# A change to a kernel

A Trainium2 kernel in raw Bass. Each change is traced through the code before it is run; then its result is given, and at the end why.

## The inputs

From the reference program:

~~~python
kernel_name = 'mk_prb_d1_jaxref_r4_6372e9'
_drawn_inputs = setup_inputs
def setup_inputs(seed: int=0):
    np.random.seed(seed)
    _w = jnp.asarray
    def _L0_attn_setup():
        import jax, jax.numpy as jnp
        import numpy as np
        EMBED_DIM = 256
        NUM_HEADS = 16
        HEAD_DIM = EMBED_DIM // NUM_HEADS
        NUM_FEATS = 64
        YAT_EPS = 0.1
        BATCH = 4
        SEQ = 1024
        def _spherical_features(x, projection):
            x_norm = x / (jnp.linalg.norm(x, axis=-1, keepdims=True) + 1e-08)
            proj = jnp.einsum('bhsd,hfd->bhsf', x_norm, projection)
            return jax.nn.relu(proj) + YAT_EPS
        key = jax.random.key(seed)
        ks = jax.random.split(key, 6)
        s = 1.0 / np.sqrt(EMBED_DIM)
        return {'x': jax.random.normal(ks[0], (BATCH, SEQ, EMBED_DIM), jnp.float32), 'Wq': jax.random.normal(ks[1], (EMBED_DIM, EMBED_DIM), jnp.float32) * s, 'bq': jnp.zeros((EMBED_DIM,), jnp.float32), 'Wk': jax.random.normal(ks[2], (EMBED_DIM, EMBED_DIM), jnp.float32) * s, 'bk': jnp.zeros((EMBED_DIM,), jnp.float32), 'Wv': jax.random.normal(ks[3], (EMBED_DIM, EMBED_DIM), jnp.float32) * s, 'bv': jnp.zeros((EMBED_DIM,), jnp.float32), 'Wo': jax.random.normal(ks[4], (EMBED_DIM, EMBED_DIM), jnp.float32) * s, 'bo': jnp.zeros((EMBED_DIM,), jnp.float32), 'projection': jax.random.normal(ks[5], (NUM_HEADS, NUM_FEATS, HEAD_DIM), jnp.float32)}
    _L0_attn_in = _L0_attn_setup()
    def _L0_ffn_setup():
        import jax, jax.numpy as jnp
        import numpy as np
        NUM_EXPERTS = 8
        TOP_K = 2
        CAP_RATIO = 1.25
        INIT_STD = 0.02
        key = jax.random.key(seed)
        k1, k2, k3, k4 = jax.random.split(key, 4)
        B, T, H, F = (4, 512, 256, 1024)
        x = jax.random.normal(k1, (B, T, H), jnp.float32)
        router_w = jax.random.normal(k2, (NUM_EXPERTS, H), jnp.float32) * INIT_STD
        w1 = jax.random.normal(k3, (NUM_EXPERTS, H, F), jnp.float32) * INIT_STD
        w2 = jax.random.normal(k4, (NUM_EXPERTS, F, H), jnp.float32) * INIT_STD
        return {'x': x, 'router_w': router_w, 'w1': w1, 'w2': w2}
    _L0_ffn_in = _L0_ffn_setup()
    _d = {'L0_attn_x': _L0_attn_in['x'], 'L0_attn_Wq': _L0_attn_in['Wq'], 'L0_attn_bq': _L0_attn_in['bq'], 'L0_attn_Wk': _L0_attn_in['Wk'], 'L0_attn_bk': _L0_attn_in['bk'], 'L0_attn_Wv': _L0_attn_in['Wv'], 'L0_attn_bv': _L0_attn_in['bv'], 'L0_attn_Wo': _L0_attn_in['Wo'], 'L0_attn_bo': _L0_attn_in['bo'], 'L0_attn_projection': _L0_attn_in['projection'], 'L0_ffn_router_w': _L0_ffn_in['router_w'], 'L0_ffn_w1': _L0_ffn_in['w1'], 'L0_ffn_w2': _L0_ffn_in['w2']}
    _x0 = _d['L0_attn_x']
    _d['L0_attn_x'] = jax.random.normal(jax.random.fold_in(jax.random.key(seed), 1), (8, 1024, 256), dtype=_x0.dtype)
    del _x0
    return _d
def setup_inputs(seed=0):
    import zlib
    import numpy as np
    out = dict(_drawn_inputs(seed))
    spreads = {'L0_attn_bq': (0.0, 0.8),
     'L0_attn_bk': (0.0, 0.8),
     'L0_attn_bv': (0.0, 0.1),
     'L0_attn_bo': (0.0, 0.1)}
    factors = {'L0_attn_Wq': 5.889, 'L0_attn_Wk': 5.289, 'L0_attn_Wv': 2.89, 'L0_attn_projection': 8.0}
    for name, (base, spread) in spreads.items():
        noise = np.random.default_rng([zlib.crc32(name.encode()), seed]).standard_normal(out[name].shape)
        drawn = base * np.exp(spread * noise) if base else spread * noise
        out[name] = jnp.asarray(drawn.astype(out[name].dtype))
    for name, factor in factors.items():
        out[name] = (out[name] * factor).astype(out[name].dtype)
    return out
~~~

## The kernel

This version passes the check below. Parts that the changes do not touch are left out, as marked.

~~~python
from contextlib import ExitStack
import concourse.bass as bass
from concourse import mybir
P = 128
B, S, D = 8, 1024, 256
H, HD, F = 16, 16, 64
E, TOPK, FF = 8, 2, 1024
N = B * S
CAP = int(1.25 * N * TOPK / E) + 1
NT = S // P
HT = NT // 2
HS = HT * P
KC = D // P
PAIRS = H // 2
# ... lines 15 to 19 left out
TRASH = E * RROWS
DUMP = TRASH + TS
# ... lines 22 to 28 stand in the diff
assert LASTG >= 5 and NG > 2
W_SCALE = 16.0
R_SCALE = 256.0
# ... lines 32 to 34 left out
MAGIC = 1597463007.0
# ... lines 36 to 40 left out
LANES = ((0, 1), (2, 3))
def prep(*names):
# ... lines 43 to 57 stand in the diff
def reader(name):
    return "act" if name in ACT_READS else "dve"
def reads(use, b):
    same = [u for u in (PREP if use[0] == "prep" else TAIL) if reader(u[1]) == reader(use[1])]
    return b * len(same) + same.index(use) + 1
# ... lines 63 to 72 stand in the diff
    def start(self, eng, b):
        self.eng, self.base, self.n = eng, b * self.per, 0
    def step(self, ins):
        self.n += 1
        ins.then_inc(self.sem, 1)
# ... lines 78 to 84 left out
def moe_attention(nc, x, Wq, bq, Wk, bk, Wv, bv, Wo, bo, proj_t, router_t, w1, w2, out):
    xrows = x.rearrange("b s d -> (b s) d")
    orows = out.rearrange("b s d -> (b s) d")
    xs = nc.dram_tensor("xn_split", [N + P, 2 * D], F16, kind="Internal").ap()
    meta = nc.dram_tensor("slot_table", [META_ROWS, 2], I32, kind="Internal").ap()
    wsplit = nc.dram_tensor("experts_split", [E, P, 4, 2, 1024], F16, kind="Internal").ap()
    with ExitStack() as ctx:
        def sb(name, shape, dt):
            return ctx.enter_context(nc.sbuf_tensor(name, shape, dt))
# ... lines 94 to 100 stand in the diff
        wo_hl = sb("wo_hl", [P, 2, KC, D], F16)
# ... lines 102 to 122 left out
        area = sb("area", [P, AREA // 4], F32)
        cursor = [EXPERT // 2]
        def view(shape, dt):
# ... lines 126 to 135 left out
            if len(shape) > 1:
# ... lines 137 to 148 stand in the diff
        rk_near = view([2, KC, 512], F32)
        rk_far = xg.rearrange("p a b c -> p (a b c)").bitcast(F32).rearrange("p (t m n) -> p t m n", t=2, m=KC)
        rk = [rk_near, rk_far]
        rq = view([PAIRS, 2, HS], F16)
# ... lines 153 to 170 left out
        w_raw = [view([1024], F32) for _ in range(2)]
        w_st = [view([2, 1024], F16) for _ in range(2)]
        bn = view([NT, 6], F32)
        mv = view([NT, 2], F32)
# ... lines 175 to 182 stand in the diff
        mi = view([NT, 8], U32)
# ... lines 184 to 186 left out
        rank = view([NT, E], F32)
# ... lines 188 to 213 left out
        bias_through, bias_split, bias_placed = sem("bias_through"), sem("bias_split"), sem("bias_placed")
# ... lines 215 to 227 left out
        xn_split = sem("xn_split")
        xl_split = sem("xl_split")
        resid_scales = sem("resid_scales")
        resid_ready = sem("resid_ready")
        xn_ready = sem("xn_ready")
        xs_stored = [sem(f"xs_stored{i}") for i in range(2)]
        prep_filled, attn_filled = sem("prep_filled"), sem("attn_filled")
# ... lines 235 to 243 left out
        vsum_ready = sem("vsum_ready")
# ... lines 245 to 256 left out
        o_ready, o_high = sem("o_ready"), sem("o_high")
# ... lines 258 to 264 stand in the diff
        experts_in = sem("experts_in")
# ... lines 266 to 274 left out
        def small_ap(phase, part, name, b, eng=None):
            i, before = small_use((part, name), b)
            if eng is not None and before is not None:
                use = before[0:2]
                eng.wait_ge(read[use[0], reader(use[1])], reads(use, before[2]))
            return small[i]
        def nth(part, name, b):
            return b * PER[part] + NTH[(part, name)]
        def wait_read(eng, part, name, b, wait=None):
            (wait or (lambda e, s_, v_: e.wait_ge(s_, v_)))(eng, read[part, reader(name)], reads((part, name), b))
        def x_in(b, half):
            return x_half[(2 * b + half) % HALVES]
# ... lines 287 to 290 left out
        def hold(eng, s, value):
            eng.wait_ge(s, value)
# ... lines 293 to 295 left out
        def w_load(sp, e, c):
            if c < 2:
                src = w1_rows[bass.ds(e * D + c * P, P), :]
                dst = w_raw[c % 2]
            else:
                src = w2_rows[bass.ds(e * FF + (c - 2) * 4 * P, 4 * P), :].rearrange("(c p) d -> p c d", p=P)
                dst = w_raw[c % 2].rearrange("p (c d) -> p c d", c=4)
            if c >= 2:
                hold(sp, w_lo, e * 4 + c - 1)
            sp.dma_start(dst, src).then_inc(w_in[c % 2], 16)
        def w_store(sp, e, c):
            dst = ws_rows[bass.ds(e * P, P), c, :]
            hold(sp, w_lo, e * 4 + c + 1)
            sp.dma_start(dst, w_st[c % 2].rearrange("p h n -> p (h n)")).then_inc(w_out[c % 2], 16)
        def x_load(sp, b, half):
            src = xrows[b * S + half * HS:b * S + half * HS + HS, :].rearrange("(t p) d -> p t d", p=P)
            n = 2 * b + half - HALVES
            if n >= 0:
                wait_read(sp, "attn", f"out{2 * (n % 2) + 1}", n // 2)
            if b > 0:
                sp.wait_ge(x_loaded[half], b * 16)
            sp.dma_start(x_in(b, half), src).then_inc(x_loaded[half], 16)
        def xs_store(sp, b, half):
            dst = xs[bass.ds(b * S + half * HS, HS), :].rearrange("(t p) n -> p t n", p=P)
            hold(sp, xl_split, b * 2 + half + 1)
            sp.dma_start(dst, xhl[half].rearrange("p t h n -> p t (h n)")).then_inc(xs_stored[half], 16)
        def out_store(sp, b, k):
            dst = orows[bass.ds(b * S + k * 2 * P, 2 * P), :].rearrange("(t p) d -> p t d", p=P)
            wait_read(sp, "attn", f"out{k}", b, hold)
            sp.dma_start(dst, osb[k % 2]).then_inc(out_stored[k % 2], 16)
        def sp_turn(sp, b, phase, x_next=True):
# ... lines 327 to 352 stand in the diff
                sp.wait_ge(mh_filled, (t - XT) * 4 + 4)
# ... lines 354 to 356 left out
        def _(sp):
            for half in range(2):
                x_load(sp, 0, half)
            for n, w in enumerate((Wq, Wk, Wv)):
                sp.dma_start(raw_w[:, :, n * D:(n + 1) * D], w.rearrange("(k p) n -> p k n", p=P)).then_inc(weights_loaded, 16)
            sp.dma_start(raw_w[:, :, 3 * D:], router_t.rearrange("(k p) n -> p k n", p=P)).then_inc(weights_loaded, 16)
# ... lines 363 to 390 left out
            for e in range(E):
                if e == 1:
# ... lines 393 to 395 left out
                    wait_read(sp, "attn", "out3", B - 1)
                    for n in range(2):
                        sp.wait_ge(out_stored[n], 16 * 2 * B)
                    sp.wait_ge(meta_stored, 16 * TOPK * NT * B)
# ... lines 400 to 409 left out
        def w_high(act, e, c, first=False):
# ... lines 411 to 419 stand in the diff
                act.wait_ge(qk_filled, b * QK_USES + half * 4 + n + 1)
                nc.scalar.activation(sq[:, side, m, :], big[n][:, :], ACT.Square,
                                     bias=bqk_w[:, side, m:m + 1]).then_inc(qk_squared, 1)
                nc.scalar.activation((q_hl, k_hl)[side][half][:, m, 0, :], big[n][:, :], ACT.Identity,
                                     bias=bqk_w[:, side, m:m + 1]).then_inc(qk_high, 1)
        def k_relu(act, b, g):
            for j in range(4):
                n = g * 4 + j
                act.wait_ge(feat_filled, b * FEAT_USES + n + 1)
                if j == 0 and g >= 2:
# ... lines 430 to 437 stand in the diff
        def take(act, phase, part, name, b):
            act.wait_ge(filled[part], nth(part, name, b))
            return small_ap(phase, part, name, b)
        def xn_high(act, b, half, first=False):
# ... lines 442 to 448 stand in the diff
                dst = xT[half].rearrange("p c (t q) -> p c t q", q=P)[:, :, 2 * j:2 * j + 2, :]
                nc.scalar.copy(dst, src).then_inc(prep_taken, 1)
        def v_copy(act, phase, b, t):
            nc.scalar.copy(v32[:, t, :], take(act, phase, "prep", f"v{t}", b)[:, 0:D + E]).then_inc(prep_taken, 1)
        def squares_copy(act, phase, b, half):
            nc.scalar.copy(nT, take(act, phase, "prep", f"nrm{half}", b)[:, :]).then_inc(prep_taken, 1)
        def resid_rows(act, b, half):
            act.wait_ge(resid_scales, b * 2 + 2)
# ... lines 457 to 471 stand in the diff
                src = f16(take(act, phase, "attn", f"oT{2 * half + j}", b)).rearrange("p (t c q) -> p t c q", t=2, c=4)
# ... lines 473 to 504 stand in the diff
                qk_read_half(act, b + 1, 0, 2, 4)
                v_copy(act, phase, b + 1, 0)
                v_copy(act, phase, b + 1, 1)
# ... lines 508 to 525 stand in the diff
                if not first:
                    act.wait_ge(mh_split, t * 4 + j - 3)
                nc.scalar.activation(h32[j].rearrange("p a b -> p (a b)"), big[j][:, :], ACT.Silu,
                                     scale=1.0 / R_SCALE).then_inc(mh_silu, 1)
        def y_scale(act, t, u, first):
# ... lines 531 to 534 left out
            for a in range(2):
                nc.scalar.activation(y_sb[u % 2][:, a, :], yb[:, a * D:(a + 1) * D], ACT.Copy,
                                     scale=mt[:, u % GRP, a, 1:2].bitcast(F32)).then_inc(my_read, 1)
        @block.scalar
        def _(act):
# ... lines 540 to 547 left out
            v_copy(act, "first", 0, 0)
            v_copy(act, "first", 0, 1)
            squares_copy(act, "first", 0, 0)
# ... lines 551 to 561 stand in the diff
            act_turn(act, B - 1, "tail")
            wait_read(act, "attn", "out3", B - 1)
            for n in range(2):
                act.wait_ge(out_stored[n], 16 * 2 * B)
# ... lines 566 to 576 left out
        def qk_project(pe, b, half, first):
            for n in range(4):
                t = half * 4 + n
                side, m = n // 2, n % 2
# ... lines 581 to 592 left out
        def x_transpose(pe, phase, b, half):
            pe.wait_ge(xl_split, b * 2 + half + 1)
            for j in range(2):
                dst = f16(small_ap(phase, "prep", f"xT{2 * half + j}", b, pe)).rearrange("p (t c q) -> p t c q", t=2, c=4)
                if j == 0:
                    pe.wait_ge(xn_split, b * 2 + half + 1)
                for tl in range(2):
                    for hl in range(2):
                        for k in range(KC):
                            mm = nc.tensor.transpose(dst[:, tl, hl * KC + k, :],
                                                     xhl[half][:, 2 * j + tl, hl, k * P:(k + 1) * P], ident16[:, :])
                mm.then_inc(prep_filled, 1)
# ... lines 605 to 610 stand in the diff
                                          w_hl[:, wl, k, 2 * D:], start=(i == 0 and k == 0), stop=(i == 2 and k == KC - 1))
            mm.then_inc(prep_filled, 1)
        def square_sums(pe, phase, b, half):
            dst = small_ap(phase, "prep", f"nrm{half}", b, pe)
            pe.wait_ge(qk_squared, b * QK_USES + half * 4 + 4)
            for g in range(4):
                mm = nc.tensor.matmul(dst[32 * g:32 * g + 32, :], hsel[:, :], sq[:, g // 2, g % 2, :], start=True, stop=True)
# ... lines 618 to 624 stand in the diff
        def k_features(pe, b, g):
            if g % 2 == 0:
                pe.wait_ge(qk_split, b * QK_USES + g // 2 * 4 + 4)
            for lanes in LANES:
# ... lines 629 to 634 left out
                for tl in range(2):
                    tok = ((2 * g + tl) % HT) * P
                    for m in range(KC):
                        c = (tl * KC + m) * P
                        for i, (kl, pl) in enumerate(PASSES):
                            for j in lanes:
                                rows_ = slice(32 * j, 32 * j + 32)
                                mm = nc.tensor.matmul(big[j][:, c:c + P], k_hl[g // 2][rows_, m, kl, tok:tok + P],
                                                      p_hl[rows_, pl, m, j * P:(j + 1) * P], start=(i == 0), stop=(i == 2))
# ... lines 644 to 657 stand in the diff
            for m in range(KC):
# ... lines 659 to 666 left out
        def q_features(pe, b, half, m):
# ... lines 668 to 681 left out
        def attend(pe, phase, b, t):
            half, tl = t // HT, t % HT
# ... lines 684 to 692 left out
        def o_transpose(pe, phase, b, half):
            for j in range(2):
                dst = f16(small_ap(phase, "attn", f"oT{2 * half + j}", b, pe)).rearrange("p (t c q) -> p t c q", t=2, c=4)
                if j == 0:
                    pe.wait_ge(o_split, b * 2 + half + 1)
                for tl in range(2):
                    for hl in range(2):
                        for m in range(KC):
                            mm = nc.tensor.transpose(dst[:, tl, hl * KC + m, :],
                                                     o_hl[:, 2 * j + tl, hl, m * P:(m + 1) * P], ident16[:, :])
                mm.then_inc(attn_filled, 1)
        def o_project(pe, phase, b, half):
            for j in range(2):
# ... lines 706 to 716 left out
                mm.then_inc(attn_filled, 1)
        def count_ranks(pe, phase, b):
            dst = small_ap(phase, "attn", "rank", b, pe)
            pe.wait_ge(masks_ready, b + 1)
            m16f = m16.rearrange("p t e -> p (t e)")
            nc.tensor.matmul(dst[:, 0:(NT + 1) * E], tri[:, :], m16f, start=True, stop=False, skip_group_check=True)
            for s in range(1, NT + 1):
                mm = nc.tensor.matmul(dst[:, s * E:(NT + 1) * E], ones16[:, :], m16f[:, 0:(NT + 1 - s) * E],
                                      start=False, stop=(s == NT), skip_group_check=True)
# ... lines 726 to 753 stand in the diff
                             start=True, stop=True).then_inc(attn_filled, 1)
            for t in range(HT - 1):
# ... lines 756 to 793 stand in the diff
            pe.wait_ge(rows_turned[t % XT], (t // XT + 1) * 32)
# ... lines 795 to 821 left out
        def _(pe):
            pe.wait_ge(pool_first, 20)
            x_transpose(pe, "first", 0, 0)
# ... lines 825 to 834 stand in the diff
                pe_turn(pe, b, "body")
            pe_turn(pe, B - 1, "tail")
            wait_read(pe, "attn", "out3", B - 1)
# ... lines 838 to 845 left out
            for g in range(1, NG - 1):
# ... lines 847 to 858 stand in the diff
            hold(pool, pool_prep, b * 2 + 1)
            nc.gpsimd.tensor_tensor(vtmp[:, 0:2, :], vtmp[:, 0:2, :], vtmp[:, 2:4, :], ALU.add).then_inc(pool_prep, 1)
            hold(pool, pool_prep, b * 2 + 2)
            nc.gpsimd.tensor_tensor(vsum[:, :, 0:HD], vtmp[:, 0, :].rearrange("p (h d) -> p h d", h=H),
                                    vtmp[:, 1, :].rearrange("p (h d) -> p h d", h=H), ALU.add).then_inc(vsum_ready, 1)
        def norm_refine(pool, b, half):
            g = nc.gpsimd
            steps = [b * 13]
            def link(ins, apart=False):
                ins.then_inc(pool_norm, 1)
# ... lines 869 to 880 left out
            g.tensor_scalar(norm[:, half], nu, 1e-8 * W_SCALE, None, ALU.add).then_inc(norm_ready, 1)
        def scatter(pool, b):
            pool.wait_ge(slots_ready, b + 1)
            for n in range(TOPK * NT):
                k, t = n // NT, n % NT
# ... lines 886 to 905 stand in the diff
        def _(pool):
# ... lines 907 to 995 left out
        def rsqrt_guess(ch, y, a, u, ready=None):
            ch.link(v.tensor_scalar(u.bitcast(I32), a.bitcast(I32), 1, None, ALU.arith_shift_right))
            ins = v.tensor_scalar(y.bitcast(I32), u.bitcast(I32), -1.0, MAGIC, ALU.mult, ALU.add)
            if ready is None:
                ch.link(ins)
            else:
                ins.then_inc(ready, 1)
# ... lines 1003 to 1008 left out
        chp, cha = Chain(dve_prep, 0), Chain(dve_attn, 0)
        def row_sums(dve, b):
            for half in range(2):
                hold(dve, x_loaded[half], (b + 1) * 16)
            for t in range(NT):
                chp.step(v.bn_stats(bn[:, t, :], x_in(b, t // HT)[:, t % HT, :]))
            chp.wait()
            for t in range(NT):
                chp.step(v.bn_aggr(mv[:, t, :], bn[:, t, :]))
# ... lines 1018 to 1034 stand in the diff
            ins.then_inc(xn_ready, 1)
# ... lines 1036 to 1041 stand in the diff
                dst = (q_hl, k_hl)[side][half]
                dve.wait_ge(qk_high, b * QK_USES + half * 4 + n + 1)
                v.scalar_tensor_tensor(dst[:, m, 1, :], big[n][:, :], bqk_w[:, side, m:m + 1], dst[:, m, 0, :],
                                       ALU.add, ALU.subtract).then_inc(qk_split, 1)
        def norms(dve, phase, b, half):
            src = drain(dve, phase, "prep", f"nrmT{half}", b)[:, :].rearrange("p (t g c) -> p t g c", t=HT, g=4)
            v.tensor_copy(nsq, src[:, :, :, 0:8]).then_inc(prep_read, 1)
            wait_read(dve, "prep", f"nrmT{half}", b)
# ... lines 1050 to 1060 left out
        def v_over_norm(dve, b, half, ch):
# ... lines 1062 to 1086 left out
        def place_read(dve, phase, b):
            src = drain(dve, phase, "attn", "rank", b)
            cha.step(v.tensor_tensor(rank, src[:, 0:NT * E].rearrange("p (t e) -> p t e", e=E),
                                     carry[:, :].unsqueeze(1).broadcast_to([P, NT, E]), ALU.add))
            cha.wait()
            v.tensor_tensor(carry[:, :], src[:, NT * E:(NT + 1) * E], carry[:, :], ALU.add).then_inc(attn_read, 1)
# ... lines 1093 to 1130 left out
        def constant_part(dve, b, half):
            wait_read(dve, "attn", "cn", b)
            if b > 0:
                dve.wait_ge(o_split, b * 2 - 1 + half)
            for t in range(HT):
                ins = v.tensor_tensor(nd[half][:, t], norm[:, half, t, 0:2, :].rearrange("p g e -> p (g e)").unsqueeze(2)
                                      .broadcast_to([P, H, HD + 1]), cn_b, ALU.mult)
                cha.step(ins)
            cha.wait()
        def attend_drain(dve, phase, b, t):
            src = drain(dve, phase, "attn", f"ab{t}", b)[:, 0:H * (HD + 1)].rearrange("p (h d) -> p h d", h=H)
            v.tensor_tensor(nd[t // HT][:, t % HT], src, nd[t // HT][:, t % HT], ALU.add).then_inc(attn_read, 1)
        def normalise(dve, b, half):
            wait_read(dve, "attn", f"ab{half * 4 + 3}", b)
            nq = norm[:, half, :, 0:2, :].rearrange("p t g e -> p t (g e)")
            cha.link(v.scalar_tensor_tensor(dn, nq, 1e-6 * P_SCALE * P_SCALE, nd[half][:, :, :, HD], ALU.mult, ALU.max))
            cha.link(v.reciprocal(dn, dn))
            ndv = nd[half].rearrange("p t h d -> p (t h) d")[:, :, 0:HD]
            v.tensor_tensor(ndv, ndv, dn.rearrange("p t h -> p (t h)").unsqueeze(2).broadcast_to([P, HT * H, HD]),
                            ALU.mult).then_inc(o_ready, 1)
        def o_low(dve, b, half):
            dve.wait_ge(o_high, b * 2 + half + 1)
            ohv = o_hl.rearrange("p t l (h d) -> p l t h d", h=H)
            v.tensor_tensor(ohv[:, 1], nd[half][:, :, :, 0:HD], ohv[:, 0], ALU.subtract).then_inc(o_split, 1)
        def out_drain(dve, phase, b, half, first):
            for j in range(2):
                k = 2 * half + j
                src = drain(dve, phase, "attn", f"out{k}", b)[:, :].rearrange("p (t d) -> p t d", t=2)
# ... lines 1159 to 1162 left out
                dve.wait_ge(resid_ready, b * 2 + half + 1)
                v.scalar_tensor_tensor(osb[k % 2], src, 1.0 / (R_SCALE * W_SCALE), x_in(b, half)[:, 2 * j:2 * j + 2, :], ALU.mult, ALU.add) \
                    .then_inc(attn_read, 1)
# ... lines 1166 to 1216 stand in the diff
            ch.start(dve, 0)
# ... lines 1218 to 1230 left out
            dve.wait_ge(vsum_ready, B)
            dve.wait_ge(vp_ready, 2 * B)
# ... lines 1233 to 1260 left out
        def _(dve):
# ... lines 1262 to 1279 left out
            for n, (c, scale) in enumerate(columns):
                ins = v.scalar_tensor_tensor(w_hl[:, 1, :, c], raw_w[:, :, c], scale, w_hl[:, 0, :, c], ALU.mult, ALU.subtract)
# ... lines 1282 to 1296 left out
            for n, (dst, src, scale) in enumerate(scaled):
                ins = v.scalar_tensor_tensor(dst[:, 1], src, scale, dst[:, 0], ALU.mult, ALU.subtract)
                if n == 0:
                    ch.step(ins)
            ins.then_inc(consts_ready, 1)
            qk_halves(dve, 0, 0)
            norms(dve, "first", 0, 0)
            v_over_norm(dve, 0, 0, chp)
            qk_halves(dve, 0, 1)
# ... lines 1306 to 1311 stand in the diff
            v.tensor_tensor(bo_hl[0:1, 1, :], bo_row, bo_hl[0:1, 0, :], ALU.subtract).then_inc(bias_split, 1)
            dve_turn(dve, 0, "body", first=True)
            for b in range(1, B - 1):
                dve_turn(dve, b, "body")
            dve_turn(dve, B - 1, "tail")
            wait_read(dve, "attn", "out3", B - 1)
# ... lines 1318 to 1321 left out
            for n in range(2):
                dve.wait_ge(out_stored[n], 16 * 2 * B)
# ... lines 1324 to 1349 left out
~~~

## The check

Each version is built for the chip and then run in the instruction-level simulator with its race detector on. The run must end, and the outputs must be finite and agree with the reference within bounds. A version can fail by a data race, a semaphore race, a deadlock, NaN or inf, wrong values, a read of memory that it has not written, or a refusal by the build. The simulator fills memory that was never written with NaN and refuses most reads of bytes that still belong to an earlier tile.

## Change 1, to the kernel above

~~~diff
--- before.py
+++ after.py
@@ -22,7 +22,7 @@
 META_ROWS = DUMP + N * TOPK
 GRP = 8
 XR = 4
-HALVES = 5
+HALVES = 6
 XT = 4
 NG = -(-MT // GRP)
 LASTG = MT - (NG - 1) * GRP
@@ -43,15 +43,17 @@
     return [("prep", n) for n in names]
 def attn(*names):
     return [("attn", n) for n in names]
-BODY = (attn("rank", "vsum", "kvT") + prep("xT0", "xT1") + attn("cn", "ab0", "ab1", "ab2", "ab3") + prep("xT2", "xT3")
-        + attn("ab4", "ab5", "ab6", "ab7") + prep("v0", "v1", "nrm0", "v2", "nrmT0", "v3") + attn("oT0", "oT1", "out0", "out1")
-        + attn("oT2", "oT3") + prep("v4", "v5") + attn("out2", "out3") + prep("v6", "nrm1", "v7", "nrmT1"))
+BODY = (attn("vsum", "kvT") + prep("xT0", "xT1") + attn("rank", "cn", "ab0", "ab1", "ab2", "ab3")
+        + prep("xT2", "xT3") + attn("ab4", "ab5", "ab6", "ab7") + prep("v0", "v1", "nrm0", "v2", "v3", "nrmT0") + attn("oT0", "oT1")
+        + attn("out0", "out1", "oT2", "oT3") + prep("nrm1", "v4", "v5", "nrmT1") + attn("out2", "out3")
+        + prep("v6", "v7"))
 PREP = [u for u in BODY if u[0] == "prep"]
 TAIL = [u for u in BODY if u[0] == "attn"]
 PER = {"prep": len(PREP), "attn": len(TAIL)}
 NTH = {use: n + 1 for part in (PREP, TAIL) for n, use in enumerate(part)}
 RANK_AT = {"body": 3, "tail": 1}
 SMALL_BANKS = 3
+SIDE = ("kvT", "cn", "nrm0", "nrmT0", "out0", "nrm1", "nrmT1")
 BIG_BANKS = 4
 ACT_READS = {"xT0", "xT1", "xT2", "xT3", "oT0", "oT1", "oT2", "oT3", "nrm0", "nrm1", "vsum", "cn"} | {f"v{t}" for t in range(NT)}
 QK_USES, FEAT_USES, QF_USES = 2 * 4, 2 * NT + 2 * PAIRS, 2 * PAIRS
@@ -63,10 +65,12 @@
 SEQ = ([(u[0], u[1], 0) for u in PREP]
        + [(u[0], u[1], b + (u[0] == "prep")) for b in range(B - 1) for u in BODY]
        + [(u[0], u[1], B - 1) for u in TAIL])
-SLOT = {use: n for n, use in enumerate(SEQ)}
+RINGS = {side: [u for u in SEQ if (u[1] in SIDE) == side] for side in (False, True)}
+SLOT = {use: n for ring in RINGS.values() for n, use in enumerate(ring)}
 def small_use(use, b):
-    n = SLOT[(use[0], use[1], b)]
-    return n % SMALL_BANKS, SEQ[n - SMALL_BANKS] if n >= SMALL_BANKS else None
+    side = use[1] in SIDE
+    n, depth = SLOT[(use[0], use[1], b)], 1 if side else SMALL_BANKS
+    return SMALL_BANKS if side else n % SMALL_BANKS, RINGS[side][n - depth] if n >= depth else None
 class Chain:
     def __init__(self, sem, per):
         self.sem, self.per = sem, per
@@ -94,7 +98,7 @@
         def sem(name):
             return ctx.enter_context(nc.semaphore(name))
         bank = [ctx.enter_context(nc.psum_tensor(f"bank{i}", [P, 512], F32)) for i in range(8)]
-        small = [bank[0], bank[1], bank[6]]
+        small = [bank[0], bank[1], bank[6], bank[7]]
         big = bank[2:6]
         kvbank = bank[7]
         w_hl = sb("w_hl", [P, 2, KC, WCOLS], F16)
@@ -137,12 +141,12 @@
                 a = a.rearrange(f"p ({' '.join(names)}) -> p {' '.join(names)}", **dict(zip(names, shape)))
             return a
         x_half = [view([HT, D], F32) for _ in range(HALVES)]
-        xn = view([HT, D], F32)
         xhl = [view([HT, 2, D], F16) for _ in range(2)]
         xT = [view([2 * KC, HS], F16) for _ in range(2)]
         q_hl = [view([KC, 2, HS], F16) for _ in range(2)]
         k_hl = [view([KC, 2, HS], F16) for _ in range(2)]
         sq = view([2, KC, HS], F32)
+        xn = sq.rearrange("p a b c -> p (a b c)").rearrange("p (h t d) -> p h t d", h=2, t=HT)
         v32 = view([NT, D + E], F32)
         vp = view([NT, H, 32], F32)
         vsum = view([H, HD + 1], F32)
@@ -175,8 +179,8 @@
         va = view([NT], F32)
         vy = view([NT], F32)
         vu = view([NT], F32)
-        grow = view([NT], F32)
-        shift = view([NT], F32)
+        grow = view([2, NT], F32)
+        shift = view([2, NT], F32)
         bo_two = view([2 * D], F16)
         r_ones = view([P], F16)
         mx = view([NT, 8], F32)
@@ -258,7 +262,7 @@
         o_split = sem("o_split")
         out_stored = [sem(f"out_stored{i}") for i in range(2)]
         w_in = [sem(f"w_in{i}") for i in range(2)]
-        w_scaled, w_hi, w_lo = sem("w_scaled"), sem("w_hi"), sem("w_lo")
+        w_hi, w_lo = sem("w_hi"), sem("w_lo")
         w_out = [sem(f"w_out{i}") for i in range(2)]
         dve_prep, dve_attn, dve_table = sem("dve_prep"), sem("dve_attn"), sem("dve_table")
         tab_ready = sem("tab_ready")
@@ -327,26 +331,24 @@
             body = phase == "body"
             if body and x_next:
                 x_load(sp, b + 2, 0)
+                x_load(sp, b + 2, 1)
             if body:
                 xs_store(sp, b + 1, 0)
+                xs_store(sp, b + 1, 1)
             w_store(sp, b, 0)
             w_load(sp, b, 2)
-            if body:
-                xs_store(sp, b + 1, 1)
             w_store(sp, b, 1)
             w_load(sp, b, 3)
-            w_store(sp, b, 2)
-            if body:
-                w_load(sp, b + 1, 0)
             out_store(sp, b, 0)
             out_store(sp, b, 1)
-            if body and x_next:
-                x_load(sp, b + 2, 1)
+            w_store(sp, b, 2)
+            if body:
+                w_load(sp, b + 1, 0)
+            w_store(sp, b, 3)
+            if body:
+                w_load(sp, b + 1, 1)
             out_store(sp, b, 2)
             out_store(sp, b, 3)
-            w_store(sp, b, 3)
-            if body:
-                w_load(sp, b + 1, 1)
         def rows_turn(sp, t):
             sp.wait_ge(rows_in[t % XR], (t // XR + 1) * 32)
             if t >= XT:
@@ -411,9 +413,7 @@
             hold(act, w_in[c % 2], (e * 2 + c // 2 + 1) * 16)
             if not (first and c < 2):
                 hold(act, w_out[c % 2], (e * 2 + c // 2) * 16)
-            nc.scalar.activation(w_raw[c % 2], w_raw[c % 2], ACT.Copy, scale=R_SCALE).then_inc(w_scaled, 1)
-            hold(act, w_scaled, e * 4 + c + 1)
-            nc.scalar.activation(w_st[c % 2][:, 0, :], w_raw[c % 2], ACT.Copy).then_inc(w_hi, 1)
+            nc.scalar.activation(w_st[c % 2][:, 0, :], w_raw[c % 2], ACT.Copy, scale=R_SCALE).then_inc(w_hi, 1)
         def qk_read_half(act, b, half, n0=0, n1=4):
             for n in range(n0, n1):
                 side, m = n // 2, n % 2
@@ -430,8 +430,8 @@
                     act.wait_ge(kv_tile_done, b * NT + 2 * (g - 1))
                 nc.scalar.activation(rk[g % 2][:, :, :, j * P:(j + 1) * P],
                                      big[j][:, :].rearrange("p (t m f) -> p t m f", t=2, m=KC), ACT.Relu).then_inc(feat_relu, 1)
-        def q_relu(act, b, half):
-            for p_ in range(PAIRS):
+        def q_relu(act, b, half, p0, p1):
+            for p_ in range(p0, p1):
                 n = 2 * NT + half * PAIRS + p_
                 act.wait_ge(feat_filled, b * FEAT_USES + n + 1)
                 nc.scalar.activation(rq[:, p_, 0, :], big[n % BIG_BANKS][:, :], ACT.Relu).then_inc(feat_relu, 1)
@@ -442,7 +442,7 @@
             if not first:
                 hold(act, xs_stored[half], b * 16)
             act.wait_ge(xn_ready, b * 2 + half + 1)
-            nc.scalar.copy(xhl[half][:, :, 0, :], xn).then_inc(xn_split, 1)
+            nc.scalar.copy(xhl[half][:, :, 0, :], xn[:, half]).then_inc(xn_split, 1)
         def xT_copy(act, phase, b, half):
             for j in range(2):
                 src = f16(take(act, phase, "prep", f"xT{2 * half + j}", b)).rearrange("p (t c q) -> p c t q", t=2, c=4)
@@ -457,15 +457,13 @@
             x_rows = x_in(b, half)
             for t in range(HT):
                 n = half * HT + t
-                ins = nc.scalar.activation(x_rows[:, t, :], x_rows[:, t, :], ACT.Identity, bias=shift[:, n:n + 1],
-                                           scale=grow[:, n:n + 1])
+                ins = nc.scalar.activation(x_rows[:, t, :], x_rows[:, t, :], ACT.Identity, bias=shift[:, b % 2, n:n + 1],
+                                           scale=grow[:, b % 2, n:n + 1])
             ins.then_inc(resid_ready, 1)
-        def last_copies(act, phase, b):
-            v_copy(act, phase, b, HT + 2)
-            squares_copy(act, phase, b, 1)
-            v_copy(act, phase, b, HT + 3)
         def o_hi(act, b, half):
             act.wait_ge(o_ready, b * 2 + half + 1)
+            if half == 1:
+                act.wait_ge(attn_filled, nth("attn", "oT1", b))
             nc.scalar.copy(o_hl.rearrange("p t l (h d) -> p l t h d", h=H)[:, 0], nd[half][:, :, :, 0:HD]).then_inc(o_high, 1)
         def oT_copy(act, phase, b, half):
             for j in range(2):
@@ -473,32 +471,30 @@
                 nc.scalar.copy(oT[:, 2 * j:2 * j + 2], src).then_inc(attn_taken, 1)
         def act_turn(act, b, phase, first=False):
             body = phase == "body"
-            k_relu(act, b, 0)
-            w_high(act, b, 0, first)
-            k_relu(act, b, 1)
+            k_relu(act, b, 2)
+            k_relu(act, b, 3)
+            if body:
+                xn_high(act, b + 1, 0)
             act.wait_ge(gate_in, b + 1)
             nc.scalar.activation(eg, dl, ACT.Exp, scale=1.0 / R_SCALE).then_inc(gate_exp, 1)
-            k_relu(act, b, 2)
-            w_high(act, b, 1, first)
-            k_relu(act, b, 3)
-            if body:
-                xn_high(act, b + 1, 0)
+            act.wait_ge(vsum_ready, b + 1)
+            q_relu(act, b, 0, 0, 4)
             nc.scalar.copy(cs_b.rearrange("p h d -> p (h d)"), take(act, phase, "attn", "vsum", b)[:, 0:H * (HD + 1)]) \
                 .then_inc(attn_taken, 1)
-            q_relu(act, b, 0)
+            if body:
+                xn_high(act, b + 1, 1)
+            q_relu(act, b, 0, 4, PAIRS)
             if body:
                 xT_copy(act, phase, b + 1, 0)
             nc.scalar.copy(cn_b.rearrange("p h d -> p (h d)"), take(act, phase, "attn", "cn", b)[:, 0:H * (HD + 1)]) \
                 .then_inc(attn_taken, 1)
-            if body:
-                xn_high(act, b + 1, 1)
-            w_high(act, b, 2)
-            if not body:
-                w_high(act, b, 3)
             act.wait_ge(attn_filled, nth("attn", f"ab{HT - 1}", b))
-            q_relu(act, b, 1)
+            q_relu(act, b, 1, 0, PAIRS)
             if body:
                 xT_copy(act, phase, b + 1, 1)
+            w_high(act, b, 0, first)
+            w_high(act, b, 1, first)
+            if body:
                 qk_read_half(act, b + 1, 0, 0, 2)
             o_hi(act, b, 0)
             if body:
@@ -508,18 +504,26 @@
                 squares_copy(act, phase, b + 1, 0)
                 v_copy(act, phase, b + 1, 2)
                 v_copy(act, phase, b + 1, 3)
+            o_hi(act, b, 1)
             oT_copy(act, phase, b, 0)
-            o_hi(act, b, 1)
             if body:
                 resid_rows(act, b + 1, 0)
                 qk_read_half(act, b + 1, 1, 0, 4)
+                w_high(act, b, 2)
+                squares_copy(act, phase, b + 1, 1)
+            oT_copy(act, phase, b, 1)
+            if not body:
+                w_high(act, b, 2)
                 w_high(act, b, 3)
-                resid_rows(act, b + 1, 1)
-            oT_copy(act, phase, b, 1)
-            if body:
-                v_copy(act, phase, b + 1, HT)
-                v_copy(act, phase, b + 1, HT + 1)
-                last_copies(act, phase, b + 1)
+                return
+            v_copy(act, phase, b + 1, HT)
+            v_copy(act, phase, b + 1, HT + 1)
+            w_high(act, b, 3)
+            k_relu(act, b + 1, 0)
+            resid_rows(act, b + 1, 1)
+            v_copy(act, phase, b + 1, HT + 2)
+            v_copy(act, phase, b + 1, HT + 3)
+            k_relu(act, b + 1, 1)
         def silu(act, t, u, first):
             for j in range(4):
                 act.wait_ge(mh_filled, t * 4 + j + 1)
@@ -551,11 +555,15 @@
             v_copy(act, "first", 0, 2)
             v_copy(act, "first", 0, 3)
             qk_read_half(act, 0, 1)
+            squares_copy(act, "first", 0, 1)
             v_copy(act, "first", 0, HT)
             v_copy(act, "first", 0, HT + 1)
-            last_copies(act, "first", 0)
+            k_relu(act, 0, 0)
             for half in range(2):
                 resid_rows(act, 0, half)
+            v_copy(act, "first", 0, HT + 2)
+            v_copy(act, "first", 0, HT + 3)
+            k_relu(act, 0, 1)
             act_turn(act, 0, "body", first=True)
             for b in range(1, B - 1):
                 act_turn(act, b, "body")
@@ -605,6 +613,8 @@
         def v_project(pe, phase, b, t):
             half, tl = t // HT, t % HT
             dst = small_ap(phase, "prep", f"v{t}", b, pe)
+            if tl == 0:
+                wait_read(pe, "prep", f"xT{2 * half + 1}", b)
             for i, (xl, wl) in enumerate(PASSES):
                 for k in range(KC):
                     mm = nc.tensor.matmul(dst[:, 0:D + E], xT[half][:, xl * KC + k, tl * P:(tl + 1) * P],
@@ -618,7 +628,6 @@
             mm.then_inc(prep_filled, 1)
         def square_turn(pe, phase, b, half):
             dst = small_ap(phase, "prep", f"nrmT{half}", b, pe)
-            wait_read(pe, "prep", f"nrm{half}", b)
             for t in range(HT):
                 mm = nc.tensor.transpose(dst[:, t * P:(t + 1) * P], nT[:, t * P:(t + 1) * P], ident32[:, :])
             mm.then_inc(prep_filled, 1)
@@ -644,14 +653,17 @@
                                 if tl == 1 and m == KC - 1 and i == 2:
                                     mm.then_inc(feat_filled, 1)
         def bias_project(pe):
+            wait_read(pe, "prep", "nrmT1", 0)
             for i, (bl, wl) in enumerate(PASSES):
                 for m in range(KC):
                     mm = nc.tensor.matmul(kvbank[0:1, 0:D], bv_hl[:, bl, m:m + 1], wo_hl[:, wl, m, :],
                                           start=(i == 0 and m == 0), stop=(i == 2 and m == KC - 1))
             mm.then_inc(bias_through, 1)
         def kv_sum(pe, b, t):
-            if b == 0 and t == 0:
-                pe.wait_ge(bias_split, 1)
+            if t == 0:
+                wait_read(pe, "prep", "nrmT1", b)
+                if b == 0:
+                    pe.wait_ge(bias_split, 1)
             pe.wait_ge(feat_relu, b * FEAT_USES + t // 2 * 4 + 4)
             if t % HT == 0:
                 pe.wait_ge(vp_ready, b * 2 + t // HT + 1)
@@ -726,28 +738,27 @@
             mm.then_inc(attn_filled, 1)
         def pe_turn(pe, b, phase):
             body = phase == "body"
-            k_features(pe, b, 0)
             for g in range(1, NT // 2):
-                k_features(pe, b, g)
+                if g > 1:
+                    k_features(pe, b, g)
                 kv_sum(pe, b, 2 * g - 2)
                 kv_sum(pe, b, 2 * g - 1)
-                if g == RANK_AT[phase]:
-                    count_ranks(pe, phase, b)
             kv_sum(pe, b, NT - 2)
+            kv_sum(pe, b, NT - 1)
+            q_features(pe, b, 0, 0)
             dst = small_ap(phase, "attn", "vsum", b, pe)
             pe.wait_ge(vsum_ready, b + 1)
             nc.tensor.matmul(dst[:, 0:H * (HD + 1)], cfeat[:, :], vsum.rearrange("p h d -> p (h d)"),
                              start=True, stop=True).then_inc(attn_filled, 1)
-            kv_sum(pe, b, NT - 1)
-            q_features(pe, b, 0, 0)
             dst = small_ap(phase, "attn", "kvT", b, pe)
             pe.wait_ge(kvt_copied, b + 1)
             for m in range(KC):
                 mm = nc.tensor.transpose(dst[:, m * P:(m + 1) * P], kvt[:, m * P:(m + 1) * P], ident32[:, :])
             mm.then_inc(attn_filled, 1)
+            if body:
+                x_transpose(pe, phase, b + 1, 0)
             q_features(pe, b, 0, 1)
-            if body:
-                x_transpose(pe, phase, b + 1, 0)
+            count_ranks(pe, phase, b)
             dst = small_ap(phase, "attn", "cn", b, pe)
             pe.wait_ge(kvf_ready, b + 1)
             nc.tensor.matmul(dst[:, 0:PAIRS * KVW], cfeat[:, :], kvf.rearrange("p a c -> p (a c)"),
@@ -756,38 +767,37 @@
                 attend(pe, phase, b, t)
             q_features(pe, b, 1, 0)
             attend(pe, phase, b, HT - 1)
+            if body:
+                x_transpose(pe, phase, b + 1, 1)
             q_features(pe, b, 1, 1)
-            if body:
-                x_transpose(pe, phase, b + 1, 1)
             for t in range(HT, NT):
                 attend(pe, phase, b, t)
-            if body:
-                qk_project(pe, b + 1, 0, False)
-                v_and_squares(pe, phase, b + 1, 0)
+            if not body:
+                o_transpose(pe, phase, b, 0)
+                o_project(pe, phase, b, 0)
+                o_transpose(pe, phase, b, 1)
+                o_project(pe, phase, b, 1)
+                return
+            qk_project(pe, b + 1, 0, False)
+            v_project(pe, phase, b + 1, 0)
+            v_project(pe, phase, b + 1, 1)
+            square_sums(pe, phase, b + 1, 0)
+            v_project(pe, phase, b + 1, 2)
+            v_project(pe, phase, b + 1, 3)
+            square_turn(pe, phase, b + 1, 0)
             o_transpose(pe, phase, b, 0)
-            if body:
-                qk_project(pe, b + 1, 1, False)
+            qk_project(pe, b + 1, 1, False)
             o_project(pe, phase, b, 0)
             o_transpose(pe, phase, b, 1)
-            if body:
-                v_and_squares(pe, phase, b + 1, 1, attended=b)
-            else:
-                o_project(pe, phase, b, 1)
-        def v_and_squares(pe, phase, b, half, attended=None):
-            v_project(pe, phase, b, half * HT)
-            v_project(pe, phase, b, half * HT + 1)
-            if attended is not None:
-                o_project(pe, phase, attended, 1)
-            if half == 0:
-                square_sums(pe, phase, b, half)
-                v_project(pe, phase, b, 2)
-                square_turn(pe, phase, b, half)
-                v_project(pe, phase, b, 3)
-            else:
-                v_project(pe, phase, b, HT + 2)
-                square_sums(pe, phase, b, half)
-                v_project(pe, phase, b, HT + 3)
-                square_turn(pe, phase, b, half)
+            square_sums(pe, phase, b + 1, 1)
+            v_project(pe, phase, b + 1, HT)
+            v_project(pe, phase, b + 1, HT + 1)
+            square_turn(pe, phase, b + 1, 1)
+            k_features(pe, b + 1, 0)
+            o_project(pe, phase, b, 1)
+            v_project(pe, phase, b + 1, HT + 2)
+            v_project(pe, phase, b + 1, HT + 3)
+            k_features(pe, b + 1, 1)
         def hidden(pe, t, u, first):
             e = pe.value_load(tab[0:1, 0, bass.ds(t, 1)], min_val=0, max_val=E - 1)
             hold(pe, experts_in, e * 16 + 16)
@@ -825,10 +835,22 @@
             pe.wait_ge(w_ready, 1)
             qk_project(pe, 0, 0, True)
             x_transpose(pe, "first", 0, 1)
-            v_and_squares(pe, "first", 0, 0)
+            v_project(pe, "first", 0, 0)
+            v_project(pe, "first", 0, 1)
+            square_sums(pe, "first", 0, 0)
+            v_project(pe, "first", 0, 2)
+            v_project(pe, "first", 0, 3)
+            square_turn(pe, "first", 0, 0)
             qk_project(pe, 0, 1, True)
-            v_and_squares(pe, "first", 0, 1)
+            square_sums(pe, "first", 0, 1)
+            v_project(pe, "first", 0, HT)
+            v_project(pe, "first", 0, HT + 1)
+            square_turn(pe, "first", 0, 1)
             pe.wait_ge(consts_ready, 1)
+            k_features(pe, 0, 0)
+            v_project(pe, "first", 0, HT + 2)
+            v_project(pe, "first", 0, HT + 3)
+            k_features(pe, 0, 1)
             bias_project(pe)
             pe_turn(pe, 0, "body")
             for b in range(1, B - 1):
@@ -847,12 +869,9 @@
                 group(g)
             group(NG - 1, last=True)
             expert_out(pe, MT - 1, LASTG - 1, False)
-        def w_low(pool, e, c):
-            hold(pool, w_hi, e * 4 + c + 1)
-            nc.gpsimd.tensor_tensor(w_st[c % 2][:, 1, :], w_raw[c % 2], w_st[c % 2][:, 0, :], ALU.subtract).then_inc(w_lo, 1)
         def x_low(pool, b, half):
             hold(pool, xn_split, b * 2 + half + 1)
-            nc.gpsimd.tensor_tensor(xhl[half][:, :, 1, :], xn, xhl[half][:, :, 0, :], ALU.subtract).then_inc(xl_split, 1)
+            nc.gpsimd.tensor_tensor(xhl[half][:, :, 1, :], xn[:, half], xhl[half][:, :, 0, :], ALU.subtract).then_inc(xl_split, 1)
         def v_total(pool, b):
             wait_read(pool, "prep", "v7", b, hold)
             nc.gpsimd.tensor_tensor(vtmp, v32[:, 0:4, 0:D], v32[:, 4:8, 0:D], ALU.add).then_inc(pool_prep, 1)
@@ -886,20 +905,12 @@
                 nc.gpsimd.indirect_dma_start(meta, bass.IndirectOffsetOnAxis(slot_i[:, k, t:t + 1], 0),
                                              rec[:, k, t, :], None).then_inc(meta_stored, 16)
         def pool_turn(pool, b, phase):
-            body = phase == "body"
-            w_low(pool, b, 0)
-            if body:
-                x_low(pool, b + 1, 0)
-            w_low(pool, b, 1)
-            if not body:
+            if phase == "tail":
                 scatter(pool, b)
-                w_low(pool, b, 2)
-                w_low(pool, b, 3)
                 return
-            x_low(pool, b + 1, 1)
-            w_low(pool, b, 2)
+            for half in range(2):
+                x_low(pool, b + 1, half)
             scatter(pool, b)
-            w_low(pool, b, 3)
             norm_refine(pool, b + 1, 1)
             v_total(pool, b + 1)
         @block.gpsimd
@@ -1018,17 +1029,17 @@
         def row_factors(dve, b):
             chp.wait()
             chp.link(v.tensor_scalar(va, mv[:, :, 1], 1e-5, None, ALU.add))
-            if b > 0:
-                dve.wait_ge(resid_ready, b * 2)
+            if b > 1:
+                dve.wait_ge(resid_ready, b * 2 - 2)
             rsqrt(chp, vy, va, vu)
-            v.tensor_scalar(grow, vy, 1.0, None, ALU.add).then_inc(resid_scales, 1)
-            v.scalar_tensor_tensor(shift, mv[:, :, 0], -1.0, vy, ALU.mult, ALU.mult).then_inc(resid_scales, 1)
+            v.tensor_scalar(grow[:, b % 2], vy, 1.0, None, ALU.add).then_inc(resid_scales, 1)
+            v.scalar_tensor_tensor(shift[:, b % 2], mv[:, :, 0], -1.0, vy, ALU.mult, ALU.mult).then_inc(resid_scales, 1)
         def normalise_rows(dve, b, half, first=False):
-            if not (first and half == 0):
-                dve.wait_ge(xl_split, b * 2 + half)
+            if not first:
+                dve.wait_ge(xl_split, b * 2 + half - 1)
             for t in range(HT):
                 n = half * HT + t
-                ins = v.tensor_scalar(xn[:, t, :], x_in(b, half)[:, t, :], mv[:, n, 0:1], vy[:, n:n + 1],
+                ins = v.tensor_scalar(xn[:, half, t, :], x_in(b, half)[:, t, :], mv[:, n, 0:1], vy[:, n:n + 1],
                                       ALU.subtract, ALU.mult)
                 if t < HT - 1:
                     chp.step(ins)
@@ -1036,6 +1047,10 @@
         def drain(dve, phase, part, name, b):
             dve.wait_ge(filled[part], nth(part, name, b))
             return small_ap(phase, part, name, b)
+        def w_low(dve, e, c):
+            dve.wait_ge(w_hi, e * 4 + c + 1)
+            v.scalar_tensor_tensor(w_st[c % 2][:, 1, :], w_raw[c % 2], R_SCALE, w_st[c % 2][:, 0, :],
+                                   ALU.mult, ALU.subtract).then_inc(w_lo, 1)
         def qk_halves(dve, b, half, n0=0, n1=4):
             for n in range(n0, n1):
                 side, m = n // 2, n % 2
@@ -1166,51 +1181,55 @@
         def dve_turn(dve, b, phase, first=False):
             body = phase == "body"
             choose(dve, b)
-            if not body:
-                place_read(dve, phase, b)
-                place(dve, b, first)
-            v_over_norm(dve, b, 1, cha)
             if body:
                 normalise_rows(dve, b + 1, 0)
-                place_read(dve, phase, b)
-            else:
-                tile_table(dve)
+                normalise_rows(dve, b + 1, 1)
             dve.wait_ge(kv_tile_done, (b + 1) * NT)
             v.tensor_copy(kvt, kvbank[:, 0:256]).then_inc(kvt_copied, 1)
             q_low(dve, b, 0, 0, 4)
             kv_build(dve, phase, b)
             q_low(dve, b, 0, 4, PAIRS)
-            if body:
-                normalise_rows(dve, b + 1, 1)
+            place_read(dve, phase, b)
+            if not body:
+                place(dve, b, first)
+                tile_table(dve)
             constant_part(dve, b, 0)
-            for t in range(HT):
+            for t in range(HT - 1):
                 attend_drain(dve, phase, b, t)
+            constant_part(dve, b, 1)
+            attend_drain(dve, phase, b, HT - 1)
             q_low(dve, b, 1, 0, 4)
-            constant_part(dve, b, 1)
             q_low(dve, b, 1, 4, PAIRS)
             for t in range(HT, NT):
                 attend_drain(dve, phase, b, t)
+            normalise(dve, b, 0)
             if body:
                 place(dve, b, first)
-            normalise(dve, b, 0)
-            if body:
                 qk_halves(dve, b + 1, 0, 0, 2)
             o_low(dve, b, 0)
             normalise(dve, b, 1)
             if body:
                 qk_halves(dve, b + 1, 0, 2, 4)
+            w_low(dve, b, 0)
+            w_low(dve, b, 1)
+            if body:
                 norms(dve, phase, b + 1, 0)
-                v_over_norm(dve, b + 1, 0, chp)
             o_low(dve, b, 1)
             if body:
                 qk_halves(dve, b + 1, 1, 0, 4)
             out_drain(dve, phase, b, 0, first)
-            if body and b + 2 < B:
-                row_sums(dve, b + 2)
-                row_factors(dve, b + 2)
+            if body:
+                v_over_norm(dve, b + 1, 0, chp)
+                if b + 2 < B:
+                    row_sums(dve, b + 2)
+                norms(dve, phase, b + 1, 1)
+            w_low(dve, b, 2)
             out_drain(dve, phase, b, 1, first)
-            if body:
-                norms(dve, phase, b + 1, 1)
+            w_low(dve, b, 3)
+            if body:
+                if b + 2 < B:
+                    row_factors(dve, b + 2)
+                v_over_norm(dve, b + 1, 1, chp)
         def tile_table(dve):
             K = RROWS // TS
             ch = Chain(dve_table, 0)
@@ -1306,6 +1325,7 @@
             norms(dve, "first", 0, 1)
             row_sums(dve, 1)
             row_factors(dve, 1)
+            v_over_norm(dve, 0, 1, chp)
             dve.wait_ge(bias_through, 1)
             ch.link(v.scalar_tensor_tensor(bo_row, kvbank[0:1, 0:D], 1.0 / R_SCALE, bo_row, ALU.mult, ALU.add))
             ch.link(v.tensor_copy(bo_hl[0:1, 0, :], bo_row))
~~~

### Trace

1. Hunks in order.
- `HALVES` 5→6.
- `BODY` reordered. `SIDE` adds a one-deep ring on `small[3] = bank[7]`, which is also `kvbank`.
- `xn` becomes a two-half view of `sq`.
- `grow`/`shift` doubled by `b % 2`.
- `w_scaled` dropped.
- SP stores and loads reordered.
- `w_high` scales directly into `w_st`. `w_low` moves from Pool to DVE.
- `q_relu` split. ACT, PE and DVE turns reordered, with `k_features`/`k_relu` groups 0 and 1 of b+1 moved into turn b.
- `o_hi` half 1 gains a wait on `oT1`. `square_turn` loses its `nrm` wait. `kv_sum` and `bias_project` gain `nrmT1` waits, and `v_project` gains an `xT` wait.
- `v_over_norm(…,1)` moves to the previous turn, on `chp`.

2. Space. A `[HT, D]` F32 view is 4·256·4 = 4096 B. `x_half` grows by one and the separate `xn` goes, so the net is 0. `grow` and `shift` each go from 32 to 64 B, so +64 B in all. `sq` holds 2·2·512 = 2048 words, and `xn` needs 2·4·256 = 2048. The `AREA` total is in left-out lines and cannot be formed.

3. Do fill orders match `BODY`? PE body: vsum, kvT, xT0-1, rank, cn, ab0-3, xT2-3, ab4-7, v0, v1, nrm0, v2, v3, nrmT0, oT0-1, out0-1, oT2-3, nrm1, v4, v5, nrmT1, out2-3, v6, v7. This is `BODY` entry by entry. ACT prep reads: xT0-3, v0, v1, nrm0, v2, v3, nrm1, v4-v7, the order `reads` counts. DVE attn reads: kvT, rank, ab0-7, out0-3, also matching. The prologue (v0, v1, nrm0, v2, v3, nrmT0, nrm1, v4, v5, nrmT1, v6, v7) agrees with `PREP`, and the tail with `TAIL`.

4. Bank 7 shared with `kvbank`: can a side tile meet the K·V sum? The side order per turn is kvT, cn, nrm0, nrmT0, out0, nrm1, nrmT1. `kv_sum(b, 0)` has `wait_read(pe, "prep", "nrmT1", b)`, the last side tile before it. kvT is written only after `pe.wait_ge(kvt_copied, b + 1)`, set by the DVE copy out of `kvbank`. `bias_project` waits for nrmT1 of batch 0, and the first `kv_sum` waits for `bias_split`, which follows the DVE read. All accesses of the bank are ordered.

5. `square_turn` lost `wait_read(… nrm …)`. Is `nT` still ordered? In the side ring nrmT0's predecessor is nrm0 and nrmT1's is nrm1, at depth 1. `small_ap(…, pe)` therefore emits exactly that wait, covering ACT's `squares_copy`. Half 1's copy waits for nrm1, which PE fills after transposing half 0's `nT`; the Trainium skill's TensorE page has matmuls complete in program order.

6. `xn` over `sq`, body. DVE writes xn for b+1 early in turn b. Batch b's last reader of `sq` is `square_sums(b,1)`, and DVE has drained nrmT1 of b in `norms(b,1)`. ACT's Square into `sq` for b+1 follows `xT_copy(b+1,1)`. That needs xT3, and `x_transpose(b+1,1)` waits `xl_split >= 2(b+1)+2`, so both Pool reads are over. In `normalise_rows` the half-0 wait for b=1 is `xl_split >= 1` and the half-1 wait is 2, the right previous users.

7. `xn` over `sq`, prologue. PE runs `qk_project(0,0)` before `x_transpose(0,1)`. Could Square n=2 of half 0 write `sq[:,1]` while `x_low(0,1)` still reads it? The ACT lines that place `qk_read_half(0,0)` relative to `xT_copy(0,1)` are left out. If the copy comes first it closes; otherwise nothing printed orders the pair. This stays open and is not established.

8. x ring. `x_load(b+2, half)` has n = 2b−2+half: half 0 waits for out1 of b−1, half 1 for out3 of b−1, the last users of that slot mod 6. For b=1, n<0. `row_factors(b)` waits `resid_ready >= 2b-2`, covering batch b−2, which used the same parity of `grow`.

9. Expert weights. `w_low` now computes R_SCALE·raw − high, the same value as before without scaling in place. `w_load(b+1,0)` has no hold of its own but follows `w_store(b,2)`, which holds `w_lo >= 4b+3`. `w_load(b+1,1)` follows `w_store(b,3)`, which holds 4b+4. Reuse of `w_st` at c=2 waits `w_out` for the c=0 store before `w_hi` can rise. DVE's scalar_tensor_tensor takes two SBUF inputs with fp16 output to SBUF, a legal form.

10. `o_hl` holds one half. `o_hi(b,1)` now precedes `oT_copy(b,0)`; its wait on `attn_filled` for oT1 means the half-0 transposes are complete. `o_low(b,1)` waits for `o_high`. Ordered.

11. Deadlock, middle of a turn. ab0's predecessor is xT0 (ACT copies it after `q_relu` 4..8); ab2's is rank, read by DVE before `constant_part`. xT2 waits for ab1 and xT3 for ab2, both drained before `constant_part(b,1)`. ACT's wait for ab3 does not depend on `q_features(1,1)`. ab5 needs xT2, copied after `q_relu(1)`, whose banks need `q_low(b,1,0,4)`, which follows ab3's drain. No cycle.

12. Deadlock, end of a turn. oT0 and oT1 need v1 and v2 read, done before `o_hi(b,1)`. DVE's `norms(b+1,0)` needs nrmT0, filled before oT0. out0 needs nrmT0 read; out1 needs v3. nrm1 needs out0 drained, and that drain follows `qk_halves(b+1,1)`, fed by ACT before `w_high(b,2)`. `w_high(b,2)` needs SP's `w_load(b,2)`, whose own hold is for `w_low(b,0)`. v4 needs out1; v5 needs oT2, copied by ACT before v4. out2 needs oT3, out3 needs v4, v6 needs v5, v7 needs out2. SP takes `out_store` 0 and 1 before `w_store(b,2)`, so osb is freed for `out_drain(1)`. No cycle; the tail runs the same way without the prep links.

13. `v32` overwrite in turn b: before `v_copy(b+1,0)` ACT waits the new `vsum_ready >= b+1` and, in `o_hi(b,0)`, `o_ready`, which DVE's `normalise` raises after `choose(b)` and `v_over_norm(b,1)`. `norm` half 1 for b+1 is rebuilt after `normalise(b,1)` on DVE. `k_relu(b+1,0)` into `rk[0]` follows `q_relu(b)`, whose features PE issues after all of batch b's kv sums.

14. The trace closes the rings, aliases and cycles it names except at two left-out points: the prologue order of step 7 and the 64 B of step 2. The riskiest new access is `xn` written over `sq`, closed in the body by the `xl_split` wait in `x_transpose(b+1,1)` and the nrmT1 drain. The forecast is a pass, with a data race in the prologue as the main alternative.

Verdict before the run: it passes the check (chance of passing: 70 in 100).

### Result

The version passed the check. It also gave the right result on a Trainium2 chip.

## Why change 1 passed

A near version failed with a data race:

~~~text
RaceCondition: Single-core race (core 0)
WRITE(area) without proper synchronization with prior op READ(area) which is PE instruction #812, but this WRITE is only synchronized with PE instructions through #807.
Prior Instruction I-4026 :  PE Matmult wait:S[o_split]>=1 out=[dt.float16@bank0_set:[[1024, 128], [1, 128]]] in=[dt.float16@ident16_set:[[128, 128], [1, 128]], dt.float16@area_set+75808:[[92992, 128], [1, 128]]] start_tensor_calc=True stop_tensor_calc=True is_transpose=True tile_size=(128, 128) tile_position=(0, 0) 
[cut]
~~~

From that version to this one:

~~~diff
--- before.py
+++ after.py
@@ -463,4 +463,6 @@
         def o_hi(act, b, half):
             act.wait_ge(o_ready, b * 2 + half + 1)
+            if half == 1:
+                act.wait_ge(attn_filled, nth("attn", "oT1", b))
             nc.scalar.copy(o_hl.rearrange("p t l (h d) -> p l t h d", h=H)[:, 0], nd[half][:, :, :, 0:HD]).then_inc(o_high, 1)
         def oT_copy(act, phase, b, half):
~~~

The easiest place to break was `o_hl`, which holds one half at a time. In the kernel before the change `oT_copy(act, phase, b, 0)` stood before `o_hi(act, b, 1)`. That copy takes `oT0` and `oT1` through `act.wait_ge(filled[part], nth(part, name, b))`, so PE had finished its half-0 transposes of `o_hl` before ACT wrote half 1 there.

The change swaps the two calls, and that protection goes with the swap. `o_ready` does not replace it: it is raised by DVE's `normalise`, which says nothing about PE's half-0 transposes of `o_hl`. The added `act.wait_ge(attn_filled, nth("attn", "oT1", b))` restores the order, since `mm.then_inc(attn_filled, 1)` sits on the last transpose of `oT1`.

The near version differs only in lacking that wait. Its message names a WRITE of `area` against a PE transpose that waits `S[o_split]>=1`, reads `area` and writes float16 into bank 0: the first `o_transpose` of half 0. That read is PE instruction #812, and the writer was ordered only through #807. The message is cut before the writer, but the one wait that separates the two versions stands directly before ACT's copy into `o_hl` in `o_hi(b, 1)`, so that copy is the write. The numbers fit: the last PE result that ACT waits for before it is `v3`, and the four transposes of `square_turn` lie between `v3` and the first `o_transpose`. The rule, an overwrite must be synchronized with an earlier read on another engine, comes from the message.

The trace in hindsight. Step 10 decided it: it names the moved `o_hi(b,1)` and the wait for oT1, which the near version lacks. The final step instead named `xn` over `sq` as riskiest; the run of the near version points to `o_hl`.

Step 8 has a false remark: "For b=1, n<0". By its own formula n = 2b−2+half, turn b=1 gives n = 0 and 1, so those loads do wait, for `out1` and `out3` of batch 0; n is negative only in turn b=0. The conclusion of the step stands. The figures of step 2 hold.

Step 7 rested on left-out prologue lines and step 2 on an unprinted `AREA` total. The pass shows the build found room and the detector met no race there in this run.

To carry over. When a copy into a single-buffered tile is moved ahead of a call that waited for the previous contents' reader, check that the copy is still ordered after that reader's completion.
